# A change to a kernel

A Trainium2 kernel in raw Bass. Each change is traced through the code before it is run; then its result is given, and at the end why.

## The inputs

From the reference program:

~~~python
kernel_name = 'mk_conv_attn_hybrid_d2_conv_nchw256_r4_36733f'
~~~

The reference program's inputs, by name, type and shape:

~~~text
x: float32 [32, 64, 16, 16]
L0_conv_w1: float32 [576, 64]
L0_conv_b1: float32 [576]
L0_conv_w2: float32 [576, 64]
L0_conv_b2: float32 [576]
L0_conv_bias: float32 [64]
L1_attn_rotations: float32 [1, 64, 4, 4]
L1_attn_norm1_g: float32 [64]
L1_attn_norm1_b: float32 [64]
L1_attn_q_w: float32 [64, 64]
L1_attn_kv_w: float32 [64, 128]
L1_attn_norm2_g: float32 [64]
L1_attn_norm2_b: float32 [64]
L1_attn_fc1_w: float32 [64, 256]
L1_attn_fc1_b: float32 [256]
L1_attn_fc2_w: float32 [256, 64]
L1_attn_fc2_b: float32 [64]
L1_ffn_router_w: float32 [8, 64]
L1_ffn_w1: float32 [8, 682, 64]
L1_ffn_w2: float32 [8, 64, 682]
L1_ffn_w3: float32 [8, 682, 64]
~~~

## The kernel

This version passes the check below. Parts that the changes do not touch are left out, as marked.

~~~python
from contextlib import ExitStack
import concourse.bass as bass
from concourse import mybir
from concourse.bass import ds
P = 128
B, C, HH, WW = 32, 64, 16, 16
N = HH * WW
T = B * N
GB = 4
NG = B // GB
GT = GB * N
NJ = GT // P
HASHES, BUCKETS = 4, 8
M = HASHES * BUCKETS
# ... lines 15 to 17 left out
NE = 8
HID = 682
CF = 5
CR = HID - CF * P
CH = CF + 1
MT = 256
# ... lines 24 to 38 left out
F16 = mybir.dt.float16
U32 = mybir.dt.uint32
I32 = mybir.dt.int32
AX = mybir.AxisListType
def hybrid_block(nc, x, conv_bias, rotations, norm1_g, norm1_b, q_w, kv_w, norm2_g, norm2_b,
                 fc1_w, fc1_b, fc2_w, fc2_b, router_w, w1, w2, w3, out):
    with ExitStack() as ctx:
        def sb(name, shape, dt=F32):
            return ctx.enter_context(nc.sbuf_tensor(name, shape, dt))
        def sem(name):
            return ctx.enter_context(nc.semaphore(name))
        rows = nc.dram_tensor("expert_rows", (NE * REG + MT, ROW), F32).ap()
        results = nc.dram_tensor("expert_results", (DUMP, C), F32).ap()
        ident = sb("ident", [P, P])
        ident16 = sb("ident16", [P, P], F16)
        pair_mean = sb("pair_mean", [P, P])
        before = sb("before", [P, P])
# ... lines 56 to 95 left out
        w2s = sb("w2s", [P, NE, CH, C])
# ... lines 97 to 114 left out
        cent_a, cent_c = sb("cent_a", [P, NJ, C]), sb("cent_c", [P, NJ, C])
# ... lines 116 to 165 left out
        lexp = sb("lexp", [P, NJ, NE])
        lden = sb("lden", [P, NJ])
        lrec = sb("lrec", [P, NJ])
        pr = sb("pr", [P, NJ, NE])
# ... lines 170 to 172 left out
        oh = sb("oh", [P, 2, NJ, NE])
        prest = sb("prest", [P, NJ, NE])
# ... lines 175 to 209 left out
        bk0 = ps("bk0", [P, 512])
        bk12 = ps("bk12", [P, 2, 512])
        bk34 = ps("bk34", [P, 2, 512])
        bk56 = ps("bk56", [P, 2, 512])
        bk7 = ps("bk7", [P, 512])
        bk5, bk6 = bk56[:, 0, :], bk56[:, 1, :]
        t_ps = bk0[:, :]
        gmean_ps = bk0[:, 0:2]
        gvar_ps = bk0[:, 8:10]
# ... lines 219 to 221 left out
        av_ps = bk5[:, 0:4 * (C + HEADS)].rearrange("p (j c) -> p j c", j=4)
        k_ps = bk34[0:C + 1, 0, 0:P]
# ... lines 224 to 233 stand in the diff
        w2_loaded = sem("w2_loaded")
        sched_ready = sem("sched_ready")
# ... lines 236 to 260 left out
        w_scale_ready = sem("w_scale_ready")
        w_max_all = sem("w_max_all")
# ... lines 263 to 270 stand in the diff
        gmean_ready = sem("gmean_ready")
        chvar_ready = sem("chvar_ready")
# ... lines 273 to 276 left out
        t_ready = sem("t_ready")
        tok_ready = sem("tok_ready")
        rot_ready = sem("rot_ready")
        q_ready = sem("q_ready")
# ... lines 281 to 291 left out
        prob_ready = sem("prob_ready")
        probt_turned = sem("probt_turned")
# ... lines 294 to 300 stand in the diff
        router_ready = sem("router_ready")
        lsub_ready = sem("lsub_ready")
        lexp_ready = sem("lexp_ready")
        passed_ready = sem("passed_ready")
        pos_ready = sem("pos_ready")
        pos_counted = sem("pos_counted")
        wtok_ready = sem("wtok_ready")
        whi_ready = sem("whi_ready")
        dst_ready = sem("dst_ready")
        srow_ready = sem("srow_ready")
        srow2_ready = sem("srow2_ready")
        scattered = sem("scattered")
# ... lines 313 to 321 left out
        n1t_ready = sem("n1t_ready")
        u_ready = sem("u_ready")
        tok_used = sem("tok_used")
        ut_ready = sem("ut_ready")
        cent2_ready = sem("cent2_ready")
        sq2_ready = sem("sq2_ready")
        vare_c_ready = sem("vare_c_ready")
        rc_ready = sem("rc_ready")
# ... lines 330 to 336 left out
        sq3_ready = sem("sq3_ready")
        wt_turned = sem("wt_turned")
# ... lines 339 to 345 stand in the diff
        NSMALL = 18
        @block.sync
        def _(sp):
# ... lines 349 to 409 left out
            def load_results(i, b):
                for k in range(2):
                    for s in range(2):
                        for f in range(2):
                            src = res_v[ds(i, 1), k, s, :, f].rearrange("i p b c -> (i p) b c")
# ... lines 415 to 423 left out
        def _(pool):
# ... lines 425 to 515 left out
            def token_rstd(a):
# ... lines 517 to 532 left out
            def residual(b):
                pool.wait_ge(att_read, 2 * b + 2)
                wait(pool, t2_ready, b)
# ... lines 536 to 559 stand in the diff
                        g.indirect_dma_start(
                            rows[0:NE * REG, :], bass.IndirectOffsetOnAxis(ap=pos[:, k, j:j + 1], axis=0),
                            srow[:, k, j, :], None).then_inc(scattered, 16)
            def largest_weight(c):
                pool.wait_ge(w_max_ready, c + 1)
                pool.sem_inc(waited, 1)
# ... lines 566 to 582 stand in the diff
                if free is not None:
                    pool.wait_ge(yout_ready[b], free)
                pool.sem_inc(waited, 1)
                g.tensor_copy(route[:, b, :, :], xin[:, b, :, C:C + 2]).then_inc(route_ready, 1)
            def store(nth, b):
                pool.wait_ge(yout_ready[b], nth + 1)
                pool.sem_inc(waited, 1)
# ... lines 590 to 603 left out
        def _(pe):
            mm = nc.tensor.matmul
            turn = nc.tensor.transpose
            pe.wait_ge(consts_ready, 2)
            mm(bk12[0:C + 1, 0, 0:C + M + 2 * C], diag_g1[:, :], proj[:, :], start=True, stop=True)
            for a in range(2):
                mm(bk12[:, 1, a:a + 1], fc1_n[0:C, a * P:(a + 1) * P], b2c[:, :], start=True, stop=True)
            turn(bk12[:, 1, 8:8 + NE], router_n[:, :], ident[0:NE, 0:NE]).then_inc(pe_setup, 1)
            pe.wait_ge(dve_setup, DVE_SETUP)
            def pair_means(a):
                wait(pe, n1t_ready, 2 * a)
                pe.wait_ge(mean_ready, a + 1)
                mm(gmean_ps, pair_mean[:, :], mv[:, :, 0], start=True, stop=True).then_inc(gmean_ready, 1)
# ... lines 617 to 649 stand in the diff
            def bucket_sums(b):
                pe.wait_ge(onehot_ready, b + 1)
                oh_v = onehot[:, :, :].rearrange("p (j h) k -> p j (h k)", j=NJ)
                for m in range(GB):
                    for f in range(2):
                        j = 4 * (m // 2) + 2 * f + m % 2
                        last = mm(pool_ps[M * m:M * (m + 1), :], oh_v[:, j, :], n1[:, j, :],
                                  start=f == 0, stop=f == 1)
                last.then_inc(pool_ready, 1)
            def turn_pooled(b):
                pe.wait_ge(pooled_ready, b + 1)
                turn(poolt_ps, pooled[:, :], ident[:, :]).then_inc(poolt_ready, 1)
            def keys_values(b):
# ... lines 663 to 666 left out
                for m in range(GB):
                    last = mm(v_ps[:, m, :], pooled_rep[:, m, :, :].rearrange("c h m -> c (h m)"), v_aug[:, :],
                              start=True, stop=True)
                last.then_inc(kv_ready, 1)
# ... lines 671 to 676 stand in the diff
                    j, m = 2 * p + bp, 2 * (p // 2) + bp
                    last = mm(bk12[:, p % 2, bp * 256:(bp + 1) * 256], qt[:, j * P:(j + 1) * P],
                              kblk[:, m, :, :].rearrange("c h m -> c (h m)"), start=True, stop=True)
                last.then_inc(s_ready, 1)
            def turn_prob(b, p):
                pe.wait_ge(prob_ready, 4 * b + p + 1)
                wait(pe, probt_ready, 4 * b + p - 1)
                for a in range(4):
                    last = turn(bk34[:, p % 2, a * P:(a + 1) * P], prob[:, p % 2, a, :], ident[:, :])
                last.then_inc(probt_turned, 1)
            def attend(b, p):
                pe.wait_ge(probt_ready, 4 * b + p + 1)
                if p == 2:
                    pe.wait_ge(att_read, 2 * b + 1)
                for bp in range(2):
                    m = 2 * (p // 2) + bp
                    for ch in range(2):
                        last = mm(av_ps[:, 2 * (p % 2) + bp, :], prob_t[:, p % 2, 2 * bp + ch, :],
                                  vblk[:, m, ch, :], start=ch == 0, stop=ch == 1)
# ... lines 696 to 711 stand in the diff
                                  start=part == 0, stop=part == 1)
                    last.then_inc(fc1_ready, 1)
            def fc2(c):
                for j in range(NJ):
                    if j % 4 == 0:
                        pe.wait_ge(hid_ready, 4 * c + 3 + j // 4)
                    for a in range(2):
                        last = mm(y_ps[:, j, :], hid[:, a, j * P:(j + 1) * P], fc2_s[:, a, :],
                                  start=a == 0, stop=a == 1)
                last.then_inc(y_ready, 1)
            def turn_wtok(c):
                pe.wait_ge(srow_ready, c + 1)
                for j in range(NJ):
# ... lines 725 to 797 stand in the diff
            def turn_rows(t, b, nth):
                pe.wait_ge(xin_loaded[b], 16 * (nth + 1))
                wait(pe, xs_ready, t)
                for h in range(2):
                    last = turn(xt_ps[:, h * P:(h + 1) * P], xin[:, b, h, 0:C].bitcast(F16), ident16[:, :])
                last.then_inc(xt_turned, 1)
            def expert_of(t):
                return pe.value_load(tile_expert[0:1, ds(t, 1)], min_val=0, max_val=NE - 1)
            def up(t, b, e, between):
                pe.wait_ge(xs_ready, t + 1)
                for q in range(CH // 2):
                    m = (3 * b + q) % 2
                    for w, bank, free, ready in ((0, bk12, silu_ready, h1_ready), (1, bk34, h_ready, h3_ready)):
                        wait(pe, free, 3 * t + q - 1)
                        for ch in range(2):
                            for part in range(2):
                                last = mm(bank[:, m, ch * MT:(ch + 1) * MT],
# ... lines 815 to 819 left out
            def down(t, b, nth, e, h):
# ... lines 821 to 823 left out
                for ch in range(CH):
                    last = mm(bk56[:, b, h * C:(h + 1) * C], hbuf[:, b, ch, h * P:(h + 1) * P],
# ... lines 826 to 842 left out
            def turn_output(k):
                for b in range(2):
                    pe.wait_ge(t3_ready, 2 * k + b + 1)
                    wait(pe, og_ready[b], k)
                    for a in range(4):
                        last = turn(bk12[:, b, a * P:(a + 1) * P], t3[:, b, 2 * a:2 * a + 2, :], ident[:, :])
                    last.then_inc(o_turned[b], 1)
            first_then_loop(pe, NG // 2, turn_output)
        @block.scalar
        def _(act):
            f = nc.scalar.activation
            act.wait_ge(consts_ready, 1)
            def store_tokens(a):
                act.wait_ge(t_ready, a + 1)
                wait(act, tok_used, a)
                f(tok[:, :, :], t_ps.rearrange("p (j c) -> p j c", j=NJ), ACT.Copy).then_inc(tok_ready, 1)
            def squares1(a):
                act.wait_ge(cent1_ready, a + 1)
                f(sq_a[:, :, :], cent_a[:, :, :], ACT.Square).then_inc(sq1_ready, 1)
# ... lines 862 to 869 stand in the diff
                for m in range(GB):
                    ins = f(pooled_rep[:, m, :, :],
                            pooled_t[0:C + 1, M * m:M * (m + 1)].unsqueeze(1).broadcast_to([C + 1, 4, M]), ACT.Copy)
                ins.then_inc(rep_ready, 1)
            def exponentials(b, p):
                act.wait_ge(ssub_ready, 4 * b + p + 1)
                wait(act, probt_turned, 4 * b + p - 1)
# ... lines 877 to 879 left out
            def store_prob(b, p):
                act.wait_ge(probt_turned, 4 * b + p + 1)
                wait(act, av_ready, 4 * b + p - 1)
                f(prob_t[:, p % 2, :, :].rearrange("p a n -> p (a n)"), bk34[:, p % 2, :], ACT.Copy)\
                    .then_inc(probt_ready, 1)
            def squares2(b):
                act.wait_ge(cent2_ready, b + 1)
                f(sq_c[:, :, :], cent_c[:, :, :], ACT.Square).then_inc(sq2_ready, 1)
            def high_n2(c):
                act.wait_ge(n2_ready, c + 1)
                f(n2s[:, :, 0:C], n2[:, :, :], ACT.Copy, scale=XS).then_inc(n2hi_ready, 1)
# ... lines 891 to 901 stand in the diff
                act.wait_ge(cent3_ready, c + 1)
                f(sq_c[:, :, :], cent_c[:, :, :], ACT.Square).then_inc(sq3_ready, 1)
            def high_wtok(c):
                act.wait_ge(wtok_ready, c + 1)
                wait(act, scattered, c * 2 * NJ * 16)
                hi = srow[:, 0, :, 0:C // 2].bitcast(F16)
                f(hi, wtok[:, :, :], ACT.Copy, scale=XS).then_inc(whi_ready, 1)
# ... lines 909 to 916 stand in the diff
                wait(act, w_turned, 4 * c)
                for t in range(2):
                    f(w_hi[:, t, :, :].rearrange("p k c -> p (k c)"), wn[:, t, :, :].rearrange("p k c -> p (k c)"),
                      ACT.Copy, scale=wscale[:, t:t + 1].bitcast(F32)).then_inc(w_hi_ready, 1)
            def store_weights(c, part):
# ... lines 922 to 954 stand in the diff
                act.wait_ge(xt_turned, t + 1)
                wait(act, h3_ready, 3 * t - 3)
                f(xs[:, b, :], bk7[:, :].bitcast(F16)[:, 0:MT], ACT.Copy).then_inc(xs_ready, 1)
            def silus(t, b):
                back = tile_back[:, ds(t, 1), 0:1].rearrange("p o n -> p (o n)")
                for q in range(CH // 2):
                    m = (3 * b + q) % 2
                    act.wait_ge(h1_ready, 3 * t + q + 1)
                    wait(act, h_ready, 3 * t + q - 1)
                    act.sem_inc(waited, 1)
                    f(silu[:, m, :], bk12[:, m, :], ACT.Silu, scale=back).then_inc(silu_ready, 1)
# ... lines 966 to 986 left out
        def _(dve):
            v = nc.vector
            tt = v.tensor_tensor
            def wide(col, n):
                return col.unsqueeze(2).broadcast_to([col.shape[0], col.shape[1], n])
# ... lines 992 to 1000 left out
            setup_done(v.tensor_copy(k_aug[0:C + 1, 0:C], bk12[0:C + 1, 0, C + M:2 * C + M]), wait=False)
            setup_done(v.tensor_copy(v_aug[:, :], bk12[0:C + 1, 0, 2 * C + M:3 * C + M]), wait=False)
            setup_done(v.tensor_copy(router_t[:, :], bk12[:, 1, 8:8 + NE]), wait=False)
            setup_done(v.tensor_scalar(fc1_s[:, :], fc1_n[:, :], g2[:, 0:1], None, ALU.mult), wait=False)
# ... lines 1005 to 1015 left out
            for m, (full, parts) in enumerate(((fc1_s, fc1_p), (router_t, router_p))):
                by = small_scale[:, m:m + 1].bitcast(F32)
                setup_done(v.tensor_scalar(parts[:, 0, :], full[:, :], by, None, ALU.mult))
# ... lines 1019 to 1025 stand in the diff
                    count[stage] += 1
                    ins.then_inc(step_sem[stage], 1)
                    dve.wait_ge(step_sem[stage], group * STEPS[stage] + count[stage])
                return done
            def channel_statistics(a):
                done = chained("a", a)
# ... lines 1032 to 1035 left out
                dve.sem_inc(waited, 1)
                v.bn_aggr(mv[:, 0, :], bst[:, 0, :])
                v.bn_aggr(mv[:, 1, :], bst[:, 1, :]).then_inc(mean_ready, 1)
            def channel_variances(a):
# ... lines 1040 to 1045 left out
            def pair_statistics(a):
# ... lines 1047 to 1050 left out
            def row_sums(a):
# ... lines 1052 to 1065 left out
                tt(hin, hin, inner[:, :, :, 2:WW + 2], ALU.add).then_inc(conv_ready, 1)
            def centre_tokens(done, src, ssum, cent, ready):
                done(v.tensor_reduce(ssum[:, :], src, AX.X, ALU.add))
                v.scalar_tensor_tensor(out=cent[:, :, :], in0=wide(ssum[:, :], C), scalar=-1.0 / C, in1=src,
                                       op0=ALU.mult, op1=ALU.add).then_inc(ready, 1)
            def centre1(a):
                dve.wait_ge(tok_ready, a + 1)
                centre_tokens(chained("a", a), tok[:, :, :], ssum_a, cent_a, cent1_ready)
            def variance1(a):
                done = chained("a", a)
                dve.wait_ge(sq1_ready, a + 1)
                done(v.tensor_reduce(ssq_a[:, :], sq_a[:, :, :], AX.X, ALU.add))
                v.tensor_scalar(v64[:, :], ssq_a[:, :], 1.0 / C, None, ALU.mult)
                v.tensor_scalar(vare_a[:, :], ssq_a[:, :], 1.0 / C, EPS, ALU.mult, ALU.add).then_inc(vare1_ready, 1)
# ... lines 1080 to 1087 stand in the diff
                dve.wait_ge(rot_ready, b + 1)
                rot = rot_ps.rearrange("p (a k) -> p a k", k=BUCKETS)
                done(v.tensor_reduce(bmax[:, :], rot, AX.X, ALU.max))
                done(tt(beq[:, :, :], rot, wide(bmax[:, :], BUCKETS), ALU.is_equal))
                rank = descend[:, :].unsqueeze(1).broadcast_to([P, NJ * HASHES, BUCKETS])
                done(tt(beq[:, :, :], beq[:, :, :], rank, ALU.mult))
                done(v.tensor_reduce(bfirst[:, :], beq[:, :, :], AX.X, ALU.max))
                tt(onehot[:, :, :], beq[:, :, :], wide(bfirst[:, :], BUCKETS), ALU.is_equal).then_inc(onehot_ready, 1)
# ... lines 1096 to 1106 left out
            def key_value_blocks(b):
# ... lines 1108 to 1115 left out
            def centre_scores(b, p):
# ... lines 1117 to 1122 left out
            def attended(b, s):
# ... lines 1124 to 1131 left out
            def centre2(b):
# ... lines 1133 to 1142 left out
            def normalise2(c):
                dve.wait_ge(rc_ready, 2 * c + 1)
                tt(n2[:, :, :], cent_c[:, :, :], wide(rc[:, :], C), ALU.mult).then_inc(n2_ready, 1)
            def low_n2(c):
# ... lines 1147 to 1150 left out
            def centre3(c):
                done = chained("c", c)
                dve.wait_ge(x2t_ready, c + 1)
                dve.wait_ge(y_ready, c + 1)
                tt(t2[:, :, :], x2t[:, :, :], y_ps, ALU.add).then_inc(t2_ready, 1)
# ... lines 1156 to 1159 left out
            def normalise3(c):
                dve.wait_ge(rc_ready, 2 * c + 2)
                tt(wtok[:, :, :], cent_c[:, :, :], wide(rc[:, :], C), ALU.mult).then_inc(wtok_ready, 1)
            def low_wtok(c):
                dve.wait_ge(wtok_ready, c + 1)
                dve.wait_ge(whi_ready, c + 1)
                hi = srow[:, 0, :, 0:C // 2].bitcast(F16)
# ... lines 1167 to 1183 stand in the diff
                    done(tt(peq[:, :, :], src, wide(pk[:, k, :], NE), ALU.is_equal))
# ... lines 1185 to 1193 stand in the diff
                done(tt(gsum[:, :], pk[:, 0, :], pk[:, 1, :], ALU.add))
                flat9 = "p e j -> p (e j)"
                v.tensor_tensor_scan(passed[:, :, :].rearrange(flat9), scan_keep[:, :, :].rearrange(flat9),
                                     picked[:, :, :].rearrange(flat9), 0.0, ALU.mult, ALU.add)\
# ... lines 1198 to 1210 stand in the diff
                    ins = tt(posk[:, k, :, :], posall[:, :, :], oh[:, k, :, :].rearrange(by_e), ALU.mult)
                done(ins)
                for k in range(2):
                    ins = v.tensor_reduce(posf[:, k, :], posk[:, k, :, :].rearrange("p e j -> p j e"), AX.X, ALU.add)
                done(ins)
                v.tensor_copy(pos[:, :, :], posf[:, :, :]).then_inc(pos_ready, 1)
# ... lines 1217 to 1220 left out
            def weight_scales(c):
                dve.wait_ge(w_max_all, c + 1)
                scales(wmax_all[:, :], wexp[:, :], wscale[:, :], wback[:, ds(c, 1), :].rearrange("p o t -> p (o t)"),
                       chained("w", c)).then_inc(w_scale_ready, 1)
            def low_weights(c):
                for t in range(2):
                    dve.wait_ge(w_hi_ready, 2 * c + t + 1)
                    flat = "p k c -> p (k c)"
                    ins = v.scalar_tensor_tensor(
                        out=w_lo[:, t, :, :].rearrange(flat), in0=wn[:, t, :, :].rearrange(flat),
# ... lines 1231 to 1282 stand in the diff
                nonlocal n
# ... lines 1284 to 1290 stand in the diff
            step_done(tt(over[:, :, :], wide(cnt8[:, :], nk), k_rows[:, :].unsqueeze(1).broadcast_to([P, NE, nk]),
                         ALU.is_gt))
            step_done(v.tensor_reduce(tiles[:, :], over[:, :, :], AX.X, ALU.add))
            tt(pad_row[:, :], cnt8[:, :], region[:, :, 0], ALU.add)
            v.tensor_scalar(adjust[:, :], tiles[:, :], -float(MT), float(REG), ALU.mult, ALU.add)
            step_done(v.tensor_tensor_scan(tiles_end[:, :], ones[:, 0:NE], tiles[:, :], 0.0, ALU.mult, ALU.add))
            step_done(tt(past[:, :, :], wide(g_no[:, :], NE), tiles_end[:, :].unsqueeze(1).broadcast_to([P, NS, NE]),
# ... lines 1298 to 1323 left out
            def gate_out(t, b, nth):
# ... lines 1325 to 1328 left out
                tt(yout[:, b, :, :], bk56[:, b, 0:2 * C].rearrange("p (h c) -> p h c", h=2),
                   wide(route[:, b, :, 0], C), ALU.mult).then_inc(yout_ready[b], 1)
# ... lines 1331 to 1338 left out
            def add_results(k):
                for b in range(2):
                    dve.wait_ge(res_loaded[b], 128 * (k + 1))
                    wait(dve, o_turned[b], k)
                    tt(t3[:, b, :, :], res[:, b, 0, :, :], res[:, b, 1, :, :], ALU.add).then_inc(t3_sum, 1)
                    dve.wait_ge(t3_sum, 2 * k + b + 1)
                    tt(t3[:, b, :, :].rearrange("p j c -> p (j c)"), t3[:, b, :, :].rearrange("p j c -> p (j c)"),
                       t2_all[:, ds(2 * k + b, 1), :, :].rearrange("p o j c -> p (o j c)"), ALU.add)\
# ... lines 1347 to 1353 stand in the diff
def run(group, step, *args):
    if group is not None:
        step(group, *args)
# ... lines 1357 to 1386 left out
~~~

## The check

Each version is built for the chip and then run in the instruction-level simulator with its race detector on. The run must end, and the outputs must be finite and agree with the reference within bounds. A version can fail by a data race, a semaphore race, a deadlock, NaN or inf, wrong values, a read of memory that it has not written, or a refusal by the build. The simulator fills memory that was never written with NaN and refuses most reads of bytes that still belong to an earlier tile.

## Change 1, to the kernel above

~~~diff
--- before.py
+++ after.py
@@ -224,10 +224,10 @@
         v_ps = bk34[:, 0, 256:512].rearrange("p (b c) -> p b c", b=GB)
         fc1_ps = [bk7[:, :], bk6]
         y_ps = bk7[:, :].rearrange("p (j c) -> p j c", j=NJ)
-        l_ps = bk7[:, 0:NJ * NE].rearrange("p (j e) -> p j e", j=NJ)
-        pos_ps = bk7[:, 128:128 + NE * NJ].rearrange("p (e j) -> p e j", e=NE)
+        l_ps = bk12[:, 0, 0:NJ * NE].rearrange("p (j e) -> p j e", j=NJ)
+        pos_ps = bk12[:, 1, 0:NE * NJ].rearrange("p (e j) -> p e j", e=NE)
         w13_q = w13[:, :, :, :, :, :].rearrange("p e t k a n -> p e (t k a) n")
-        w_turn_ps = [bk6.bitcast(F16), bk7[:, :].bitcast(F16), bk6.bitcast(F16)]
+        w_turn_ps = bk0[:, :].bitcast(F16)
         waited = sem("waited")
         small_loaded = sem("small_loaded")
         experts_loaded = sem("experts_loaded")
@@ -263,8 +263,7 @@
         w_hi_ready = sem("w_hi_ready")
         w_parts_ready = sem("w_parts_ready")
         w_turned = sem("w_turned")
-        w_stored_act = sem("w_stored_act")
-        w_stored_dve = sem("w_stored_dve")
+        w_stored = sem("w_stored")
         x_loaded = sem("x_loaded")
         x_used = sem("x_used")
         mean_ready = sem("mean_ready")
@@ -294,7 +293,6 @@
         probt_ready = sem("probt_ready")
         av_ready = sem("av_ready")
         x2t_ready = sem("x2t_ready")
-        x2_ready = sem("x2_ready")
         fc1_ready = sem("fc1_ready")
         hid_ready = sem("hid_ready")
         y_ready = sem("y_ready")
@@ -339,7 +337,8 @@
         wt_ready = sem("wt_ready")
         att_read = sem("att_read")
         sums_kept = sem("sums_kept")
-        a_step, b_step, c_step, w_step = sem("a_step"), sem("b_step"), sem("c_step"), sem("w_step")
+        a_step, b_step, c_step, d_step = sem("a_step"), sem("b_step"), sem("c_step"), sem("d_step")
+        w_step = sem("w_step")
         x_rows = x.rearrange("b c h w -> (b c) (h w)")
         x_groups = x_rows.rearrange("(g s p) n -> g p s n", g=NG, s=2)
         block = ctx.enter_context(nc.Block())
@@ -536,24 +535,24 @@
                 g.tensor_tensor(x2t[:, :, :].rearrange("p j c -> p (j c)"),
                                 u_tok[:, :, :].rearrange("p j c -> p (j c)"),
                                 att[:, :, :, :].rearrange("p s j c -> p (s j c)"), ALU.add).then_inc(x2t_ready, 1)
-            def token_sum(a):
-                pool.wait_ge(tok_ready, a + 1)
-                wait(pool, x2t_ready, a)
+            def token_sum(b):
+                pool.wait_ge(tok_ready, b + 1)
+                wait(pool, x2t_ready, b)
                 g.tensor_tensor(u_tok[:, :, :], tok[:, :, :],
                                 fc2_bias[:, :].unsqueeze(1).broadcast_to([P, NJ, C]), ALU.add).then_inc(tok_used, 1)
-                pool.wait_ge(tok_used, a + 1)
-                pool.wait_ge(u_ready, a + 1)
+                pool.wait_ge(tok_used, b + 1)
+                pool.wait_ge(u_ready, b + 1)
                 g.tensor_tensor(u_tok[:, :, :], u_tok[:, :, :], u[:, :, :], ALU.add).then_inc(ut_ready, 1)
-            def complete_rows(c):
-                wait(pool, scattered, c * 2 * NJ * 16)
+            def complete_rows(d):
+                wait(pool, scattered, d * 2 * NJ * 16)
                 dst = srow[:, :, :, ROW - 1]
                 g.tensor_tensor(dst, dst, c_group[:, :, :], ALU.add).then_inc(dst_ready, 1)
-                pool.wait_ge(srow_ready, c + 1)
+                pool.wait_ge(srow_ready, d + 1)
                 pool.sem_inc(waited, 1)
                 g.tensor_copy(srow[:, 1, :, 0:C], srow[:, 0, :, 0:C]).then_inc(srow2_ready, 1)
-            def scatter(c, tiles_):
-                pool.wait_ge(srow2_ready, c + 1)
-                pool.wait_ge(pos_ready, c + 1)
+            def scatter(d, tiles_):
+                pool.wait_ge(srow2_ready, d + 1)
+                pool.wait_ge(pos_ready, d + 1)
                 pool.sem_inc(waited, 1)
                 for j in tiles_:
                     for k in range(2):
@@ -566,17 +565,16 @@
                 g.partition_all_reduce(wmax_all[:, :], wmax[:, :], P, bass.bass_isa.ReduceOp.max)\
                     .then_inc(w_max_all, 1)
             def iteration(a=None, b=None, c=None, d=None):
+                run(d, complete_rows)
                 run(c, late_rstd, 1)
-                run(d, scatter, (4,))
                 run(a, group_rstd)
+                run(b, token_sum)
                 run(c, largest_weight)
-                run(d, scatter, (5, 6, 7))
+                run(d, scatter, (0, 1, 2, 3, 4, 5))
+                run(a, token_rstd)
+                run(d, scatter, (6, 7))
                 run(c, late_rstd, 2)
-                run(a, token_rstd)
-                run(c, complete_rows)
                 run(b, residual)
-                run(a, token_sum)
-                run(c, scatter, (0, 1, 2, 3))
             pipeline(pool, iteration)
             def take_route(nth, b, free=None):
                 pool.wait_ge(xin_loaded[b], 16 * (nth + 1))
@@ -617,33 +615,35 @@
             def pair_variances(a):
                 pe.wait_ge(chvar_ready, a + 1)
                 mm(gvar_ps, pair_mean[:, :], chvar[:, :], start=True, stop=True).then_inc(gvar_done, 1)
-            def convolution(a):
+            def convolution(a, s):
                 pe.wait_ge(conv_ready, a + 1)
-                for s in range(2):
+                if True:
                     for f in range(2):
                         o = t_ps[:, (2 * s + f) * P:(2 * s + f + 1) * P]
                         h0 = f * HH // 2
                         mm(o, xres[:, s, h0:h0 + 8, :], ident[:, :], start=True, stop=False)
                         for dy in range(3):
                             last = mm(o, hsum[:, s, h0 + dy:h0 + dy + 8, :], ident[:, :], start=False, stop=dy == 2)
-                last.then_inc(t_ready, 1)
+                if s == 1:
+                    last.then_inc(t_ready, 1)
             def turn_n1(a):
                 pe.wait_ge(n1_ready, a + 1)
+                wait(pe, w_stored, 4 * (a - 1))
                 for h in range(2):
                     if h == 1:
                         pe.wait_ge(n1t_ready, 2 * a + 1)
                     for j in range(4):
                         last = turn(bk0[0:C + 1, j * P:(j + 1) * P], n1[:, 4 * h + j, :], ident[:, :])
                     last.then_inc(n1_turned, 1)
-            def rotate(a):
-                pe.wait_ge(n1t_ready, 2 * a + 2)
-                wait(pe, att_read, 2 * a)
+            def rotate(b):
+                pe.wait_ge(n1t_ready, 2 * b + 2)
+                wait(pe, att_read, 2 * b)
                 for j in range(NJ):
                     last = mm(rot_ps[:, j * M:(j + 1) * M], n1t[:, j * P:(j + 1) * P], rot_aug[:, :],
                               start=True, stop=True)
                 last.then_inc(rot_ready, 1)
-            def queries(a):
-                wait(pe, probt_ready, 4 * a)
+            def queries(b):
+                wait(pe, probt_ready, 4 * b)
                 for h in range(2):
                     last = mm(bk34[0:C + 1, h, :], q_aug[:, :], n1t[:, h * 512:(h + 1) * 512], start=True, stop=True)
                 last.then_inc(q_ready, 1)
@@ -671,6 +671,8 @@
             def scores(b, p):
                 if p == 0:
                     pe.wait_ge(blk_ready, b + 1)
+                if p == 1:
+                    wait(pe, pos_ready, b - 1)
                 if p >= 2:
                     pe.wait_ge(ssub_ready, 4 * b + p - 1)
                 for bp in range(2):
@@ -696,16 +698,14 @@
                 last.then_inc(av_ready, 1)
             def turn_n2(c):
                 pe.wait_ge(n2s_ready, c + 1)
-                wait(pe, w_stored_act, 2 * c)
-                wait(pe, w_stored_dve, 2 * c)
                 for j in range(NJ):
                     last = turn(bk6.bitcast(F16)[:, j * P:(j + 1) * P], n2s[:, j, :], ident16[:, :])
                 last.then_inc(n2_turned, 1)
-            def fc1(c):
+            def fc1(c, h):
                 pe.wait_ge(n2t_ready, c + 1)
-                for q in range(4):
-                    h, a = q // 2, q % 2
-                    if q >= 2:
+                for a in range(2):
+                    q = 2 * h + a
+                    if h == 1:
                         pe.wait_ge(hid_ready, 4 * c + q - 1)
                     for part in range(2):
                         last = mm(fc1_ps[a], fc1_p[:, part, a * P:(a + 1) * P], n2t[:, h * 512:(h + 1) * 512],
@@ -725,73 +725,72 @@
                     last = turn(bk6.bitcast(F16)[:, j * P:(j + 1) * P], srow[:, 0, j, 0:C].bitcast(F16),
                                 ident16[:, :])
                 last.then_inc(wt_turned, 1)
-            def router(c):
-                pe.wait_ge(wt_ready, c + 1)
+            def router(d):
+                pe.wait_ge(wt_ready, d + 1)
                 for j in range(NJ):
                     for part in range(2):
                         last = mm(l_ps[:, j, :], wtok_t[:, j * P:(j + 1) * P], router_p[:, part, :],
                                   start=part == 0, stop=part == 1)
                 last.then_inc(router_ready, 1)
-            def places(c):
-                pe.wait_ge(passed_ready, c + 1)
+            def places(d):
+                pe.wait_ge(passed_ready, d + 1)
                 mm(pos_ps, before[:, :], picked[:, :, 1:NJ + 1], start=True, stop=False)
                 mm(pos_ps, ones[:, :], passed[:, :, 0:NJ], start=False, stop=True).then_inc(pos_counted, 1)
             def turn_weights(c, part):
+                wait(pe, w_stored, 4 * c + part)
                 if part == 0:
                     pe.wait_ge(w_parts_ready, c + 1)
-                if part == 1:
-                    pe.wait_ge(pos_ready, c + 1)
-                if part >= 2:
-                    pe.wait_ge(w_stored_act, 2 * c + part - 1)
                 if part == 3:
                     pe.wait_ge(w2_loaded, 16 * c + 16)
                     pe.sem_inc(waited, 1)
                     for ch in range(CH):
                         src = w2n[:, ch:CF * P:CF] if ch < CF else w2n[:, CF * P:CH * P]
-                        last = turn(bk7[:, ch * C:(ch + 1) * C], src, ident[0:C, 0:C])
+                        last = turn(bk0[:, ch * C:(ch + 1) * C], src, ident[0:C, 0:C])
                 else:
                     pe.sem_inc(waited, 1)
                     for q in range(8 * part, 8 * part + 8):
                         t, ch, low = q // (2 * CH), q // 2 % CH, q % 2
                         for copy in range(2):
-                            last = turn(w_turn_ps[part][copy * C:(copy + 1) * C, (q % 8) * P:(q % 8 + 1) * P],
+                            last = turn(w_turn_ps[copy * C:(copy + 1) * C, (q % 8) * P:(q % 8 + 1) * P],
                                         (w_hi, w_lo)[low][:, t, ch, :], ident16[:, :])
                 last.then_inc(w_turned, 1)
             def iteration(a=None, b=None, c=None, d=None):
+                run(a, pair_means)
+                run(b, rotate)
+                run(b, queries)
+                run(d, router)
                 run(b, bucket_sums)
-                run(a, pair_means)
+                run(a, pair_variances)
                 run(b, turn_pooled)
-                run(a, pair_variances)
                 run(b, keys_values)
                 run(c, turn_n2)
+                run(d, places)
+                run(a, convolution, 0)
+                run(c, fc1, 0)
                 run(b, scores, 0)
+                run(a, convolution, 1)
                 run(b, scores, 1)
-                run(c, fc1)
-                run(a, convolution)
+                run(c, fc1, 1)
                 run(b, turn_prob, 0)
                 run(b, scores, 2)
-                run(c, fc2)
                 run(b, turn_prob, 1)
                 run(b, scores, 3)
                 run(b, attend, 0)
                 run(b, attend, 1)
+                run(c, fc2)
                 run(b, turn_prob, 2)
+                run(c, turn_weights, 0)
+                run(b, attend, 2)
                 run(b, turn_prob, 3)
-                run(b, attend, 2)
+                run(c, turn_weights, 1)
+                run(b, attend, 3)
+                run(c, turn_weights, 2)
+                run(c, turn_weights, 3)
                 run(a, turn_n1)
                 run(c, turn_wtok)
-                run(b, attend, 3)
-                run(c, router)
-                run(a, rotate)
-                run(a, queries)
-                run(c, turn_weights, 0)
-                run(c, places)
-                for part in (1, 2, 3):
-                    run(c, turn_weights, part)
             pipeline(pe, iteration)
             pe.wait_ge(sums_kept, NG)
-            pe.wait_ge(w_stored_act, 2 * NG)
-            pe.wait_ge(w_stored_dve, 2 * NG)
+            pe.wait_ge(w_stored, 4 * NG)
             mm(bk7[:, 0:NE], ones[:, :], picked[:, :, 0], start=True, stop=True).then_inc(counted, 1)
             pe.wait_ge(sched_ready, 1)
             xt_ps = bk7[:, :].bitcast(F16)
@@ -862,8 +861,8 @@
             def store_n1t(a, h):
                 act.wait_ge(n1_turned, 2 * a + h + 1)
                 f(n1t[:, h * 512:(h + 1) * 512], bk0[0:C + 1, :], ACT.Copy).then_inc(n1t_ready, 1)
-            def store_queries(a):
-                act.wait_ge(q_ready, a + 1)
+            def store_queries(b):
+                act.wait_ge(q_ready, b + 1)
                 f(qt[:, :], bk34[0:C + 1, :, :].rearrange("c a n -> c (a n)"), ACT.Copy).then_inc(qt_ready, 1)
             def repeat_pooled(b):
                 act.wait_ge(pooledt_ready, b + 1)
@@ -891,11 +890,10 @@
             def store_n2t(c):
                 act.wait_ge(n2_turned, c + 1)
                 f(n2t, bk6.bitcast(F16), ACT.Copy).then_inc(n2t_ready, 1)
-            def gelus(c):
+            def gelus(c, h):
                 back = small_back[:, 0:1].bitcast(F32)
-                for q in range(4):
-                    h, a = q // 2, q % 2
-                    act.wait_ge(fc1_ready, 4 * c + q + 1)
+                for a in range(2):
+                    act.wait_ge(fc1_ready, 4 * c + 2 * h + a + 1)
                     f(hid[:, a, h * 512:(h + 1) * 512], fc1_ps[a], ACT.Gelu, bias=fc1_bias[:, a:a + 1], scale=back)\
                         .then_inc(hid_ready, 1)
             def squares3(c):
@@ -909,8 +907,8 @@
             def store_wtok(c):
                 act.wait_ge(wt_turned, c + 1)
                 f(wtok_t, bk6.bitcast(F16), ACT.Copy).then_inc(wt_ready, 1)
-            def router_exp(c):
-                act.wait_ge(lsub_ready, c + 1)
+            def router_exp(d):
+                act.wait_ge(lsub_ready, d + 1)
                 f(lexp[:, :, :], lsub[:, :, :], ACT.Exp, scale=small_back[:, 1:2].bitcast(F32)).then_inc(lexp_ready, 1)
             def high_weights(c):
                 act.wait_ge(w_scale_ready, c + 1)
@@ -922,33 +920,34 @@
                 act.wait_ge(w_turned, 4 * c + part + 1)
                 act.sem_inc(waited, 1)
                 f(w13_q[:, ds(c, 1), 8 * part:8 * part + 8, :].rearrange("p o q n -> p (o q n)"),
-                  w_turn_ps[part], ACT.Copy).then_inc(w_stored_act, 1)
+                  w_turn_ps, ACT.Copy).then_inc(w_stored, 1)
             def iteration(a=None, b=None, c=None, d=None):
+                run(b, store_queries)
+                run(d, router_exp)
                 run(b, repeat_pooled)
                 run(c, high_n2)
                 run(c, store_n2t)
-                run(c, gelus)
+                run(c, gelus, 0)
+                run(a, store_tokens)
+                run(c, gelus, 1)
                 run(b, exponentials, 0)
-                run(a, store_tokens)
                 run(b, exponentials, 1)
+                run(c, high_weights)
+                run(a, squares1)
                 run(b, store_prob, 0)
-                run(c, squares3)
                 run(b, store_prob, 1)
-                run(a, squares1)
                 run(b, exponentials, 2)
                 run(b, exponentials, 3)
+                run(c, squares3)
                 run(b, store_prob, 2)
+                run(c, store_weights, 0)
                 run(b, store_prob, 3)
+                run(c, store_weights, 1)
+                run(b, squares2)
                 run(c, high_wtok)
                 run(a, store_n1t, 0)
                 run(a, store_n1t, 1)
                 run(c, store_wtok)
-                run(c, router_exp)
-                run(b, squares2)
-                run(c, high_weights)
-                run(a, store_queries)
-                run(c, store_weights, 0)
-                run(c, store_weights, 1)
             pipeline(act, iteration)
             act.wait_ge(sched_ready, 2)
             def store_xs(t, b):
@@ -1019,7 +1018,7 @@
                 setup_done(v.scalar_tensor_tensor(out=parts[:, 1, :], in0=full[:, :], scalar=by, in1=parts[:, 0, :],
                                                   op0=ALU.mult, op1=ALU.subtract))
             assert setup[0] == DVE_SETUP
-            step_sem = dict(a=a_step, b=b_step, c=c_step, w=w_step)
+            step_sem = dict(a=a_step, b=b_step, c=c_step, d=d_step, w=w_step)
             count = {}
             def chained(stage, group):
                 def done(ins):
@@ -1080,8 +1079,8 @@
             def normalise1(a):
                 dve.wait_ge(r12_ready, a + 1)
                 tt(n1[:, :, 0:C], cent_a[:, :, :], wide(r12[:, :], C), ALU.mult).then_inc(n1_ready, 1)
-            def normalise0(a):
-                wait(dve, ut_ready, a)
+            def normalise0(b):
+                wait(dve, ut_ready, b)
                 tt(u[:, :, :], cent_a[:, :, :], wide(r1[:, :], C), ALU.mult).then_inc(u_ready, 1)
             def buckets(b):
                 done = chained("b", b)
@@ -1167,17 +1166,13 @@
                 lo = srow[:, 0, :, C // 2:C].bitcast(F16)
                 v.scalar_tensor_tensor(out=lo, in0=wtok[:, :, :], scalar=XS, in1=hi, op0=ALU.mult,
                                        op1=ALU.subtract).then_inc(srow_ready, 1)
-            def centre_logits(c):
-                done = chained("c", c)
-                dve.wait_ge(router_ready, c + 1)
+            def centre_logits(d):
+                done = chained("d", d)
+                dve.wait_ge(router_ready, d + 1)
                 done(v.tensor_reduce(lmax[:, :], l_ps, AX.X, ALU.max))
                 tt(lsub[:, :, :], l_ps, wide(lmax[:, :], NE), ALU.subtract).then_inc(lsub_ready, 1)
-            def picks(c):
-                done = chained("c", c)
-                dve.wait_ge(lexp_ready, c + 1)
-                done(v.tensor_reduce(lden[:, :], lexp[:, :, :], AX.X, ALU.add))
-                done(v.reciprocal(lrec[:, :], lden[:, :]))
-                done(tt(pr[:, :, :], lexp[:, :, :], wide(lrec[:, :], NE), ALU.mult))
+            def picks(d, half):
+                done = chained("d", d)
                 order = descend[:, :].unsqueeze(1).broadcast_to([P, NJ, NE])
                 def pick(src, k):
                     done(v.tensor_reduce(pk[:, k, :], src, AX.X, ALU.max))
@@ -1185,9 +1180,15 @@
                     done(tt(peq[:, :, :], peq[:, :, :], order, ALU.mult))
                     done(v.tensor_reduce(pfirst[:, :], peq[:, :, :], AX.X, ALU.max))
                     done(tt(oh[:, k, :, :], peq[:, :, :], wide(pfirst[:, :], NE), ALU.is_equal))
-                pick(pr[:, :, :], 0)
-                done(v.scalar_tensor_tensor(out=prest[:, :, :], in0=oh[:, 0, :, :], scalar=-2.0, in1=pr[:, :, :],
-                                            op0=ALU.mult, op1=ALU.add))
+                if half == 0:
+                    dve.wait_ge(lexp_ready, d + 1)
+                    done(v.tensor_reduce(lden[:, :], lexp[:, :, :], AX.X, ALU.add))
+                    done(v.reciprocal(lrec[:, :], lden[:, :]))
+                    done(tt(pr[:, :, :], lexp[:, :, :], wide(lrec[:, :], NE), ALU.mult))
+                    pick(pr[:, :, :], 0)
+                    done(v.scalar_tensor_tensor(out=prest[:, :, :], in0=oh[:, 0, :, :], scalar=-2.0,
+                                                in1=pr[:, :, :], op0=ALU.mult, op1=ALU.add))
+                    return
                 pick(prest[:, :, :], 1)
                 by_e = "p j e -> p e j"
                 tt(picked[:, :, 1:NJ + 1], oh[:, 0, :, :].rearrange(by_e), oh[:, 1, :, :].rearrange(by_e), ALU.add)
@@ -1198,13 +1199,13 @@
                     .then_inc(passed_ready, 1)
                 done(v.tensor_scalar(gsum[:, :], gsum[:, :], 1e-9, None, ALU.add))
                 done(v.reciprocal(grec[:, :], gsum[:, :]))
-                dve.wait_ge(dst_ready, c + 1)
+                dve.wait_ge(dst_ready, d + 1)
                 for k in range(2):
                     tt(srow[:, k, :, C], pk[:, k, :], grec[:, :], ALU.mult)
-            def row_places(c):
-                done = chained("c", c)
+            def row_places(d):
+                done = chained("d", d)
                 by_e = "p j e -> p e j"
-                dve.wait_ge(pos_counted, c + 1)
+                dve.wait_ge(pos_counted, d + 1)
                 v.tensor_copy(picked[:, :, 0], passed[:, :, NJ]).then_inc(sums_kept, 1)
                 done(tt(posall[:, :, :], pos_ps, region[:, :, :], ALU.add))
                 for k in range(2):
@@ -1231,52 +1232,53 @@
                         scalar=wscale[:, t:t + 1].bitcast(F32), in1=w_hi[:, t, :, :].rearrange(flat),
                         op0=ALU.mult, op1=ALU.subtract)
                 ins.then_inc(w_parts_ready, 1)
-            def store_weights(c):
-                dve.wait_ge(w_turned, 4 * c + 3)
+            def store_weights(c, part):
+                dve.wait_ge(w_turned, 4 * c + part + 1)
                 dve.sem_inc(waited, 1)
-                v.tensor_copy(w13_q[:, ds(c, 1), 16:24, :].rearrange("p o q n -> p (o q n)"), w_turn_ps[2])\
-                    .then_inc(w_stored_dve, 1)
-                dve.wait_ge(w_turned, 4 * c + 4)
-                dve.sem_inc(waited, 1)
-                v.tensor_copy(w2s[:, ds(c, 1), :, :].rearrange("p o k c -> p (o k c)"), bk7[:, 0:CH * C])\
-                    .then_inc(w_stored_dve, 1)
+                if part == 2:
+                    dst, src = w13_q[:, ds(c, 1), 16:24, :].rearrange("p o q n -> p (o q n)"), w_turn_ps
+                else:
+                    dst, src = w2s[:, ds(c, 1), :, :].rearrange("p o k c -> p (o k c)"), bk0[:, 0:CH * C]
+                v.tensor_copy(dst, src).then_inc(w_stored, 1)
             def iteration(a=None, b=None, c=None, d=None):
                 count.update(dict.fromkeys(STEPS, 0))
+                run(a, channel_statistics)
+                run(b, normalise0)
                 run(b, buckets)
-                run(a, channel_statistics)
+                run(d, centre_logits)
+                run(a, channel_variances)
                 run(c, variance_c, 2, sq2_ready)
                 run(b, bucket_means)
-                run(a, channel_variances)
+                run(a, pair_statistics)
+                run(d, picks, 0)
                 run(b, store_pooled)
-                run(a, pair_statistics)
+                run(c, normalise2)
+                run(d, picks, 1)
+                run(c, low_n2)
+                run(b, key_value_blocks)
+                run(a, row_sums)
+                run(d, row_places)
                 run(c, largest_weight)
-                run(c, normalise2)
-                run(b, key_value_blocks)
-                run(c, low_n2)
-                run(a, row_sums)
                 run(b, centre_scores, 0)
                 run(b, centre_scores, 1)
-                run(c, centre3)
+                run(c, weight_scales)
                 run(a, centre1)
                 run(b, centre_scores, 2)
+                run(a, variance1)
+                run(b, centre_scores, 3)
+                run(c, low_weights)
+                run(c, centre3)
+                run(b, attended, 0)
                 run(c, variance_c, 3, sq3_ready)
-                run(b, centre_scores, 3)
-                run(a, variance1)
-                run(b, attended, 0)
+                run(b, attended, 1)
+                run(c, store_weights, 2)
+                run(b, centre2)
                 run(c, normalise3)
+                run(c, store_weights, 3)
                 run(a, normalise1)
                 run(c, low_wtok)
-                run(b, attended, 1)
-                run(c, weight_scales)
-                run(b, centre2)
-                run(c, centre_logits)
-                run(a, normalise0)
-                run(c, low_weights)
-                run(c, picks)
-                run(c, row_places)
-                run(c, store_weights)
-                done_stages = dict(a=a, b=b, c=c, w=c)
-                assert all(done_stages[k] is None or count[k] == STEPS[k] for k in STEPS), count
+                groups = dict(a=a, b=b, c=c, d=d, w=c)
+                assert all(groups[k] is None or count[k] == STEPS[k] for k in STEPS), count
             pipeline(dve, iteration)
             n = 0
             def step_done(ins):
@@ -1284,7 +1286,7 @@
                 n += 1
                 ins.then_inc(sched_step, 1)
                 dve.wait_ge(sched_step, n)
-            dve.wait_ge(w_stored_dve, 2 * NG)
+            dve.wait_ge(w_stored, 4 * NG)
             dve.wait_ge(counted, 1)
             step_done(v.tensor_copy(cnt8[:, :], bk7[:, 0:NE]))
             nk = T // MT
@@ -1347,7 +1349,7 @@
                         .then_inc(t3_ready, 1)
             first_then_loop(dve, NG // 2, add_results)
 DVE_SETUP = 14
-STEPS = dict(a=7, b=14, c=24, w=2)
+STEPS = dict(a=7, b=14, c=3, d=21, w=2)
 def wait(engine, semaphore, value):
     if not isinstance(value, int) or value > 0:
         engine.wait_ge(semaphore, value)
~~~

### Trace

1. The hunks, in order.
- PSUM views: `l_ps` moves to bk12 bank 0, `pos_ps` to bk12 bank 1, and `w_turn_ps` to bk0 for all parts.
- Semaphores: `w_stored_act` and `w_stored_dve` become `w_stored`; `x2_ready` goes; `d_step` comes.
- Pool: `token_sum` becomes stage b and `complete_rows` stage d; scatters are split (0..5) and (6,7); the order changes.
- PE: `convolution` and `fc1` are split in halves; `turn_n1` waits on `w_stored`; `rotate` and `queries` become stage b; `scores` p=1 waits on `pos_ready`; `router` and `places` become stage d; `turn_weights` waits `w_stored` at 4c+part; new order and tail wait.
- ACT: `store_queries` b, `gelus` halved, `router_exp` d, weight copies on `w_stored`; new order.
- DVE: `normalise0` b, logits, picks and places d with `picks` halved, `store_weights` per part; new order, in which `centre2` precedes `normalise3`; STEPS changes.

2. Stage numbers. The old `run(d, scatter, ...)` finishes the group that c began one trip earlier, so trip i has a=i, b=i-1, c=i-2, d=i-3. The pipeline helper itself is left out.

3. Are two incrementers of `w_stored` a semaphore race? For c=0: PE turns part 0, ACT stores it (1); PE waits 1, turns part 1, ACT stores (2); PE waits 2, turns part 2, DVE stores (3); PE waits 3, turns part 3, DVE stores (4). For c=1 the values run 4 to 8. Each increment follows the previous one through PE's wait, so no mixture can meet a wait. The last value is 4*NG=32, as both tail waits ask.

4. Is bk0 free when weights are turned? `turn_weights(c,0)` waits `w_parts_ready`. DVE's `low_weights(c)` comes after `centre1(a)`, which waits `tok_ready` a+1, so ACT has finished reading `t_ps`. In the other direction `turn_n1(a)` waits `w_stored` 4*(a-1): a=2 gives 4, which is c=0 complete; a=1 gives 0, with no c. `pair_means(a)` waits `n1t_ready` 2a, after the previous `turn_n1`. bk0 closes.

5. bk12. `router(d)` writes bank 0. In the previous trip `turn_prob(b,3)` waited for `prob_ready`, which follows `ssub_ready`, so the scores had been read. `scores(b,0)` follows `places(d)` on PE, which waits `passed_ready`; DVE reaches that only past `lexp_ready`, hence after `l_ps` was read. `pos_ps` in bank 1 is overwritten by `scores(b,1)`, which waits `pos_ready` b-1: b=2 needs 1, group 0, equal to d. `done(tt(posall...` is complete before that increment.

6. Step counts. Stage d: logits 1; half 0: three, a pick of 5, prest 1, so 9; half 1: a pick of 5, gsum 1, two more, so 8; places 3. That sums to 21. Old c=24 leaves 3 for c. Both match STEPS.

7. Split accumulation. Each `convolution` output region runs start=True and three adds before the next region opens, and s=0 ends wholly before `fc1(c,0)`. `t_ready` rises once, after s=1. `gelus` waits 4c+2h+a+1, the old numbers. No partial sum is cut.

8. Moved stage b work. `normalise0(b)` reads `cent_a` at the start of the trip; `centre1(a)` overwrites it later on DVE, past the `done` waits of `buckets(b)`. Pool's `token_sum(b)` waits `u_ready` before `token_rstd(a)` can replace `r1`. `n1t` is read by `rotate` and `queries` before PE issues `turn_n1(a)`, whose completion lets ACT overwrite it.

9. Is there a cycle? PE reaches `fc2(c)` with `probt_ready` 4b+2, given by ACT before `squares3`. DVE's `centre3` then gets `y_ready`; ACT's `squares3` gets `cent3_ready` and goes on to `store_prob(2)`. PE's `turn_weights(c,0)` needs `low_weights`, placed before `centre3`. `attend 2` gets `att_read` from `attended(b,0)`. Then store part 0, `store_prob 3`, store part 1, part 2 on DVE, and part 3 follow in PE's order. Pool's `residual(b)` needs `att_read` 2b+2 and can run before `centre2(b)`. `high_wtok(c)` needs `scattered` at 256c, which scatter(d) completes. No cycle appears in the printed waits.

10. The shared buffer `cent_c`. Which data does each reader meet? ACT's `squares2(b)` waits `cent2_ready` b+1 and reads `cent_c`; `normalise2(c)` also reads `cent_c`. The body of `centre2` is left out, yet these two printed readers show that it leaves its result in `cent_c`. `squares3(c)` waits `cent3_ready` and reads `cent_c` too, so `centre3` writes the same buffer. There is one allocation, `[P, NJ, C]`, without a slot index.

11. The old DVE order was `centre3(c)`, `variance_c 3`, `normalise3(c)`, ..., `centre2(b)`. The new one is `run(c, centre3)`, `run(b, attended, 0)`, `run(c, variance_c, 3, sq3_ready)`, `run(b, attended, 1)`, `run(c, store_weights, 2)`, `run(b, centre2)`, `run(c, normalise3)`. Trip 2 (a=2, b=1, c=0): `centre3(0)` leaves group 0's centred `t2`; `centre2(1)` replaces it with group 1's centred residual; then `tt(wtok, cent_c, wide(rc), ALU.mult)` multiplies group 1's values by group 0's rstd.

12. Can a wait or copy save it? `normalise3` waits only `rc_ready` 2c+2, and no other buffer holds the centred values. A middle trip (b=5, c=4) repeats this. Only c=7, where b is None, is right. The wrong `wtok` feeds `high_wtok`, `low_wtok`, the routing and the expert inputs for groups 0 to 6.

13. Would it show as a race first? `centre2` and `normalise3` are both on DVE, in order. `squares3(c)` finished reading before `variance_c 3` passed `sq3_ready`, and `squares2(b)` only reads. `sq_c` is rewritten after `cent2_ready`, behind variance 3's read. All accesses are ordered, and the values stay finite: a product of centred data and a valid rstd.

14. Weighing. Banks, counters and waits close on the printed lines; left-out lines (`rot_ps`, `pool_ps`, any use of `x2_ready`) cannot be checked. The overwrite of `cent_c` before `normalise3` is certain on every schedule and gives tokens another group's normalised input, with different routes. The forecast is a run that ends with finite but wrong outputs.

Verdict before the run: it gives wrong values (chance of passing: 4 in 100).

### Result

The version failed with a data race.

~~~text
RaceCondition: Single-core race (core 0)
READ(cent_c) without proper synchronization with prior op WRITE(cent_c) which is DVE instruction #161, but this READ is only synchronized with DVE instructions through #160.
Prior Instruction I-4133 : DVE TensorScalarPtr wait:S[b_step]>=28 out=[dt.float32@cent_c_set:[[512, 128], [1, 512]]] in=[dt.float32@ssum_c_set:[[8, 128], [1, 8], [0, 64]], -0.015625, dt.float32@x2_set:[[512, 128], [1, 512]]] op0=AluOpType.mult reverse0=False op1=AluOpType.add reverse1=False apply_transpose=False is_tensor_scalar_addr=False is_scalar_tensor_tensor=True is_tensor_tensor_scan=False negate_second_output=False  update:S[cent2_ready]++1
Current Instruction I-4135 : DVE TensorTensor wait:S[rc_ready]>=2 out=[dt.float32@wtok_set:[[512, 128], [1, 512]]] in=[dt.float32@cent_c_set:[[512, 128], [1, 512]], dt.float32@rc_set:[[8, 128], [1, 8], [0, 64]]] op=AluOpType.mult  update:S[wtok_ready]++1
~~~

## Trying a fix

Step 11 found the order fault: I-4133, `centre2(1)`, rewrites `cent_c` before I-4135, `normalise3(0)`, reads it. The wait `rc_ready` >= 2 covers DVE only through #160, not write #161, so a race shows before wrong values. The repair tried here puts that read ahead of `centre2`.

~~~diff
--- before.py
+++ after.py
@@ -1273,6 +1273,6 @@
                 run(b, attended, 1)
                 run(c, store_weights, 2)
+                run(c, normalise3)
                 run(b, centre2)
-                run(c, normalise3)
                 run(c, store_weights, 3)
                 run(a, normalise1)
~~~

`normalise3(c)` again meets the data of `centre3(c)`, whose completion `squares3`, `variance_c` 3 and `rc_ready` carry. `centre2(b)` then fills `cent_c` for `squares2` and the next trip's `normalise2`. Pool's `late_rstd` 2 precedes `residual(b)`, and neither needs `centre2`, so the swap adds no cycle; ACT's `squares2` merely waits for it. Step counts stay. The remaining risk is another fault in left-out lines or aliases that this first race hid. Chance of passing: 82 in 100.

The patched version passed the check.

The pass confirms that the swap removes the race and keeps the outputs within bounds; the patched version was not run on a chip. It cures the fault and keeps the rest of the change. It gives up `centre2(b)` starting ahead of `normalise3(c)`'s wait. A second centred buffer could also serve, if room is found for it in SBUF. The try's sentence that the wait `rc_ready` >= 2 covers DVE through #160 is not right: that wait descends from group 0's variance, which is earlier. The message gives #160 as the limit of all the waits together, and the nearest printed one is `b_step` >= 28 on I-4133, for the reduction that comes before the write. The try's claims that `rc_ready` carries the completion of `centre3(c)` and that `late_rstd` 2 does not need `centre2` rest partly on left-out lines, the bodies of `variance_c` and `late_rstd`. No other hunk was tested alone.

## Why change 1 failed

The deciding rule starts from the Trainium skill's VectorE page: the DRAIN does not make a read after a write on the same engine safe. In the check such a pair on VectorE needs a wait or an explicit drain, and queue order does not supply it.

Before the change, `centre3(c)` was the last writer of `cent_c` ahead of `normalise3(c)`. DVE had already waited for it through ACT: `squares3` waits `cent3_ready`, and `variance_c` is given `sq3_ready`. The change put `run(b, centre2)` directly before `run(c, normalise3)`, so the last writer became `centre2(b)`, which no wait ahead of the read covers. A wait on `cent2_ready` alone would have silenced the race and left the wrong group's data in the product.

A chip would be harmed too: by the code's order, `normalise3` reads a buffer already given to the wrong group, with a possibly stale tail besides.

The trace in hindsight. Step 13 went wrong. It said "`centre2` and `normalise3` are both on DVE, in order" and "All accesses are ordered", taking issue order on the queue for completion order. `normalise3` shows one wait, `dve.wait_ge(rc_ready, 2 * c + 2)`, which descends from group c's variance and not from `centre2(b)`. The writer raises `cent2_ready`, whose printed waiter is ACT's `squares2`. The code's own `chained` helper, which waits on `step_sem` after each `done` instruction, shows that DVE results are awaited even on DVE.

Steps 10 to 12 found the right pair, the right trip and the right overwrite. Their wrong values would follow if the program were run on without the detector (not run), but the race on that same read is met first. Step 14 repeated step 13's error in its ranking. The counts in steps 3, 6 and 9 (32, 21 and 256) hold on recount, and the patched version passed with them unchanged.

To carry over. When a reordering puts a DVE writer of a shared buffer directly before a DVE reader that belonged to the old contents, check both whose data is read and which semaphore wait covers that write. Issue order on VectorE helps to answer the first question; it does not answer the second.
